# A change to a kernel

A Trainium2 kernel in raw Bass. Each change is traced through the code before it is run; then its result is given, and at the end why.

## The inputs

From the reference program:

~~~python
kernel_name = 'mk_seq_postln_d1_jaxref_r8_c23313'
_drawn_inputs = setup_inputs
def setup_inputs(seed: int=0):
    np.random.seed(seed)
    _w = jnp.asarray
    def _L0_attn_setup():
        import math
        import jax, jax.numpy as jnp
        import numpy as np
        B, C, D = (4, 256, 128)
        DQ = DV = 64
        H = 16
        key = jax.random.key(seed)
        kx, kq, kk, kv, kw = jax.random.split(key, 5)
        x = jax.random.normal(kx, (B, C, D), dtype=jnp.float32)
        Q = jax.random.normal(kq, (DQ, D, H), dtype=jnp.float32) / math.sqrt(D)
        K = jax.random.normal(kk, (DQ, D, H), dtype=jnp.float32) / math.sqrt(D)
        V = jax.random.normal(kv, (DV, D, H), dtype=jnp.float32) / math.sqrt(D)
        W = jax.random.normal(kw, (D, DV, H), dtype=jnp.float32) / math.sqrt(DV)
        return {'x': x, 'Q': Q, 'K': K, 'V': V, 'W': W}
    _L0_attn_in = _L0_attn_setup()
    def _L0_ffn_setup():
        import jax, jax.numpy as jnp
        import numpy as np
        B, T, C, H, E, K = (4, 128, 128, 512, 8, 2)
        key = jax.random.key(seed)
        ks = jax.random.split(key, 5)
        scale = 0.02
        return {'x': jax.random.normal(ks[0], (B, T, C), dtype=jnp.float32), 'Wg': jax.random.normal(ks[1], (C, E), dtype=jnp.float32) * scale, 'W1': jax.random.normal(ks[2], (E, C, H), dtype=jnp.float32) * scale, 'W3': jax.random.normal(ks[3], (E, C, H), dtype=jnp.float32) * scale, 'W2': jax.random.normal(ks[4], (E, H, C), dtype=jnp.float32) * scale}
    _L0_ffn_in = _L0_ffn_setup()
    _d = {'L0_attn_x': _L0_attn_in['x'], 'L0_attn_Q': _L0_attn_in['Q'], 'L0_attn_K': _L0_attn_in['K'], 'L0_attn_V': _L0_attn_in['V'], 'L0_attn_W': _L0_attn_in['W'], 'L0_ffn_Wg': _L0_ffn_in['Wg'], 'L0_ffn_W1': _L0_ffn_in['W1'], 'L0_ffn_W3': _L0_ffn_in['W3'], 'L0_ffn_W2': _L0_ffn_in['W2']}
    _x0 = _d['L0_attn_x']
    _d['L0_attn_x'] = jax.random.normal(jax.random.fold_in(jax.random.key(seed), 1), (32, 256, 128), dtype=_x0.dtype)
    del _x0
    return _d
def setup_inputs(seed=0):
    import zlib
    import numpy as np
    out = dict(_drawn_inputs(seed))
    spreads = {}
    factors = {'L0_attn_Q': 8.0,
     'L0_attn_K': 8.0,
     'L0_ffn_Wg': 7.786,
     'L0_ffn_W1': 6.866,
     'L0_ffn_W3': 6.826,
     'L0_ffn_W2': 6.834}
    for name, (base, spread) in spreads.items():
        noise = np.random.default_rng([zlib.crc32(name.encode()), seed]).standard_normal(out[name].shape)
        drawn = base * np.exp(spread * noise) if base else spread * noise
        out[name] = jnp.asarray(drawn.astype(out[name].dtype))
    for name, factor in factors.items():
        out[name] = (out[name] * factor).astype(out[name].dtype)
    return out
~~~

## The kernel

This version passes the check below. Parts that the changes do not touch are left out, as marked.

~~~python
from contextlib import ExitStack
import concourse.bass as bass
from concourse import mybir
F32 = mybir.dt.float32
F32R = mybir.dt.float32r
BF16 = mybir.dt.bfloat16
I32 = mybir.dt.int32
U32 = mybir.dt.uint32
ALU = mybir.AluOpType
ACT = mybir.ActivationFunctionType
AX = mybir.AxisListType
P = 128
BIG = 1.0e30
EPS = 1e-05
def wait_alone(eng, met, *waits):
    waits = [(s, c if isinstance(c, int) else eng.to_reg(c)) for s, c in waits]
    eng.wait_ge(met, 1)
    for s, c in waits:
        if not isinstance(c, int) or c > 0:
            eng.wait_ge(s, c)
def attention_phase(nc, ctx, keep, xT, x, wq, wk, wv, wz, wg, w1, w3, w2, x1_dram, slot_list):
    NB, C, D = x.shape
    N = NB * C
    E = wg.shape[1]
    F = w1.shape[2]
    GROUPS = 2 * (C // P) * 2
    H, HD = 16, 64
    NP = H // 2
    CHOOSE, ASSIGN, SCATTER = NP - 2, NP, NP
    U_LAG = 2
    UC = 8
    TC = C // P
    TRIPS = NB // 2
    SCALE = 1.0 / P
    RAW = 8
    REGION = N
    def sb(name, shape, dt=F32):
        return ctx.enter_context(nc.sbuf_tensor(name, shape, dt))
    def sem(name):
        return ctx.enter_context(nc.semaphore(name))
# ... lines 41 to 57 left out
    stats = [sb(f"stats{i}", [P, TC, 6]) for i in range(2)]
    mv = [sb(f"mv{i}", [P, TC, 2]) for i in range(2)]
    veps = [sb(f"veps{i}", [P, TC]) for i in range(2)]
    rstd = [sb(f"rstd{i}", [P, TC]) for i in range(2)]
# ... lines 62 to 84 left out
    TILES = table.shape[2]
# ... lines 86 to 101 left out
    x1_cen = [sb(f"x1_cen{i}", [P, TC, D]) for i in range(2)]
    neghalf = sb("neghalf", [P, TC])
    eps = sb("eps", [P, TC])
    ident = keep["ident"]
    mask = sb("mask", [P, 2 * P])
    S = [ctx.enter_context(nc.psum_tensor(f"psS{i}", [P, 1024], F32)) for i in range(2)]
    T = ctx.enter_context(nc.psum_tensor("psT", [P, 512], F32))
    Z = [ctx.enter_context(nc.psum_tensor(f"psZ{i}", [P, 512], F32)) for i in range(2)]
    M = ctx.enter_context(nc.psum_tensor("psM", [P, 512], F32))
    WQK = [S[n // 2][:, n % 2 * 512:n % 2 * 512 + 512] for n in range(4)]
    WVZ = [T[:], Z[0][:], Z[1][:], M[:]]
    SCORES = [[(h * C, C), (2 * C + h * P, P)] for h in range(2)]
    BLOCKS = [[(2 * C + h * P, h * C, 0, 0), (h * C, h * C + P, 0, 1), (h * C + P, 2 * C + h * P, 1, 1)] for h in range(2)]
# ... lines 115 to 168 left out
    def wait(eng, s, count):
        if not isinstance(count, int) or count > 0:
            eng.wait_ge(s, count)
    w_hi, w_lo, count = keep["w_hi"], keep["w_lo"], keep["count"]
    pieces = [(m, e) for m in range(2) for e in range(E)]
    def raw_piece(n):
        n %= RAW
        return w_raw[:, n // 2, (n % 2) * F:(n % 2 + 1) * F]
    class At:
        def __init__(self, i, k, first, last):
            self.i, self.k, self.first, self.last = i, k, first, last
            self.kb, self.hp = k // NP, k % NP
        def pair(self, off):
            return self.i * (2 * NP) + (self.k + off)
        def has(self, off):
            return (not self.first or self.k + off >= 0) and (not self.last or self.k + off < 2 * NP)
        def batch(self, off):
            return self.i * 2 + (self.kb + off)
        def has_batch(self, off):
            return (not self.first or self.kb + off >= 0) and (not self.last or self.kb + off < 2)
        def u_piece(self):
            off = 1 if self.hp >= U_LAG else 0
            if self.has_batch(off) and not (self.first and self.kb + off == 0):
                return off, (self.hp - U_LAG) % UC
            return None
        def has_route(self, hp):
            return self.k % (2 * NP) == hp and not (self.first and self.k < 2 * NP)
        def trip(self):
            return self.i + (self.k // (2 * NP) - 1)
        def hp_of(self, off):
            return (self.k + off) % NP
        def par(self, off):
            return (self.k + off) % 2
        def bpar(self, off):
            return (self.kb + off) % 2
    def trips(eng, step, tail):
        for k in range(2 * NP):
            step(At(0, k, True, False))
        with eng.Fori(1, TRIPS - 1) as i:
            for k in range(2 * NP):
                step(At(i, k, False, False))
        for k in range(2 * NP + tail):
            step(At(TRIPS - 1, k, False, True))
    DRAIN = 2 * NP
    @block.sync
    def _(sp):
        def load_xT(b, j):
            sp.dma_start(xT_raw[j][:], xT[bass.ds(b, 1)].rearrange("b p c -> p (b c)")).then_inc(xt_landed[j], 16)
        load_xT(0, 0)
        for dst, w in ((wk_raw, wk), (wq_raw, wq)):
            sp.dma_start(dst, w).then_inc(wqk_landed, 16)
        for dst, w in ((wv_raw, wv), (wz_raw, wz)):
            sp.dma_start(dst, w).then_inc(wvz_landed, 16)
        def load_x(b, j):
            sp.dma_start(x_res[j][:], x[bass.ds(b, 1)].rearrange("b (t p) d -> p (b t) d", p=P)).then_inc(xr_landed[j], 16)
        def step(at):
            if at.hp != 0:
                return
            if at.has_batch(2):
                wait(sp, xt_split, at.batch(1))
                load_xT(at.batch(2), at.bpar(2))
            if at.has_batch(-1):
                wait(sp, x1_ready, at.batch(0))
                sp.dma_start(x1_dram[bass.ds(at.batch(-1), 1)].rearrange("b (t p) d -> p (b t) d", p=P),
                             x1_cur[at.bpar(-1)][:]).then_inc(x1_stored[at.bpar(-1)], 16)
            if at.has_batch(1):
                wait(sp, r_ready, at.batch(0))
                load_x(at.batch(1), at.bpar(1))
        load_x(0, 0)
        load_xT(1, 1)
        sp.dma_start(wg_sb[:], wg).then_inc(wg_landed, 16)
        trips(sp, step, 1 + NP)
        for j in range(2):
            sp.wait_ge(x1_stored[j], 16 * TRIPS)
    @block.gpsimd
    def _(pool):
# ... lines 245 to 247 left out
        nc.gpsimd.memset(ones_b[:], 1.0).then_inc(consts, 1)
        nc.gpsimd.memset(neghalf[:], -0.5).then_inc(consts, 1)
        nc.gpsimd.memset(eps[:], EPS).then_inc(consts, 1)
        pool.wait_ge(consts, 6)
        nc.gpsimd.affine_select(out=ident[:], in_=ident[:], compare_op=ALU.not_equal, fill=1.0, base=0,
# ... lines 253 to 270 left out
        def load_piece(n):
            m, e = pieces[n]
            pool.dma_start(raw_piece(n), (w1, w3)[m][e]).then_inc(f_landed[n % RAW], 16)
        def split_piece(n):
            m, e = pieces[n]
            pool.wait_ge(f_hi_done, n + 1)
            nc.gpsimd.tensor_tensor(w_lo[m][:, e], raw_piece(n), w_hi[m][:, e].bitcast(F32), ALU.subtract).then_inc(f_ready, 1)
            if n + RAW < len(pieces):
                pool.wait_ge(f_ready, n + 1)
                load_piece(n + RAW)
        def written(t, g):
            return t * (GROUPS * 16) + (g + 1) * 16
        def advance(t):
            pool.wait_ge(lists_written, written(t, 0))
            places = entry[:, :, 0:2].bitcast(I32)
            nc.gpsimd.tensor_tensor(places, places, entry_step[:], ALU.add).then_inc(entry_next, 1)
        def scatter(t, g):
            wait_alone(pool, consts, (entry_ready, t + 1), (lists_written, written(t, g)))
            nc.gpsimd.indirect_dma_start(out=slot_list, out_offset=bass.IndirectOffsetOnAxis(ap=slot_u[:, g:g + 1], axis=0),
                                         in_=entry[:, g], in_offset=None).then_inc(lists_written, 16)
        def scale(at):
            n = at.pair(0)
            j = at.par(0)
            pool.wait_ge(rinv_done, n + 1)
            for c, (o, w) in enumerate(SCORES[0]):
                p = p_sb[j][:, o:o + 2 * w].rearrange("p (h k) -> p h k", h=2)
                last = nc.gpsimd.tensor_tensor(p, p, rinv[j][:, :, c:c + 1].to_broadcast([P, 2, w]), ALU.mult)
            last.then_inc(p_scaled, 1)
        def split(b, j, n_trip):
            pool.wait_ge(xt_landed[j], n_trip)
            wait(pool, scores_done, (b - 1) * NP)
            wait(pool, u_done, (b - 1) * UC)
            pool.wait_ge(xt_hi_done, b + 1)
            nc.gpsimd.tensor_tensor(xT_lo[j][:], xT_raw[j][:], xT_hi[j][:].bitcast(F32), ALU.subtract).then_inc(xt_split, 1)
        def step(at):
# ... lines 306 to 308 left out
            if at.has(0):
                scale(at)
            if at.has_route(CHOOSE):
                advance(at.trip())
# ... lines 313 to 316 left out
            if at.hp == 2 and at.has_batch(-1):
# ... lines 318 to 320 left out
                if not (at.first and at.kb < 3):
                    wait(pool, x1_stored[j], at.i * 16 + ((at.kb - 1) // 2) * 16)
                nc.gpsimd.tensor_tensor(veps[j][:], mv[j][:, :, 1], eps[:], ALU.add).then_inc(veps_done, 1)
                pool.wait_ge(veps_done, b + 1)
                nc.gpsimd.tensor_tensor(rstd[j][:], veps[j][:], neghalf[:], ALU.pow).then_inc(rstd_done, 1)
                pool.wait_ge(rstd_done, b + 1)
                nc.gpsimd.tensor_tensor(x1_cen[j][:], r_sb[j][:], mv[j][:, :, 0:1].to_broadcast([P, TC, D]),
                                        ALU.subtract).then_inc(cen_done, 1)
                pool.wait_ge(cen_done, b + 1)
                nc.gpsimd.tensor_tensor(x1_cur[j][:], x1_cen[j][:], rstd[j][:].unsqueeze(2).to_broadcast([P, TC, D]),
                                        ALU.mult).then_inc(x1_ready, 1)
        for n in range(RAW):
            load_piece(n)
# ... lines 334 to 343 left out
    def _(act):
        def w_high(ready, products, hi, scale):
            act.wait_ge(ready, 1)
            for q, product in enumerate(products):
                nc.scalar.activation(hi[:, q * 512:q * 512 + 512], product, ACT.Copy, scale=scale).then_inc(w_hi_done, 1)
        def t_high(at, off):
            n = at.pair(off)
            act.wait_ge(t_done, n + 1)
            wait(act, scores_done, n - 1)
            nc.scalar.activation(t_hi[at.par(off)][:], T[:], ACT.Copy).then_inc(t_hi_done, 1)
        def xt_high(b, j, n_trip):
            act.wait_ge(xt_landed[j], n_trip)
            wait(act, scores_done, (b - 1) * NP)
            wait(act, u_done, (b - 1) * UC)
            nc.scalar.activation(xT_hi[j][:], xT_raw[j][:], ACT.Copy).then_inc(xt_hi_done, 1)
        def u_copy(b, j, c):
            act.wait_ge(u_done, b * UC + (c + 1))
            if c == 0:
                wait(act, z_step, (b - 1) * NP)
            t, quarter = c % 2, c // 2
            nc.scalar.activation(u_sb[j][:, t, quarter * 512:quarter * 512 + 512], M[:], ACT.Copy).then_inc(u_evac, 1)
        def step(at):
            if at.has(1):
                t_high(at, 1)
            if at.has(0):
# ... lines 369 to 372 left out
                for c in range(2):
                    act.wait_ge(max_done, n * 4 + (c * 2 + 2))
                    for h in range(2):
                        o, w = SCORES[h][c]
                        nc.scalar.activation(p_sb[j][:, o:o + w], S[j][:, o:o + w], ACT.Exp, bias=nmax[j][:, h, c:c + 1],
                                             scale=-1.0, accum_out=rsum[j][:, h, c:c + 1]).then_inc(p_ready, 1)
            if at.first and 2 * at.k < len(pieces):
                for n in (2 * at.k, 2 * at.k + 1):
# ... lines 381 to 405 left out
    def _(dve):
        def w_low(products, hi, lo, scale, before):
            for q, product in enumerate(products):
                cols = slice(q * 512, q * 512 + 512)
                dve.wait_ge(w_hi_done, before + q + 1)
                nc.vector.scalar_tensor_tensor(out=lo[:, cols], in0=product, scalar=scale, in1=hi[:, cols].bitcast(F32),
                                               op0=ALU.mult, op1=ALU.subtract).then_inc(w_ready, 1)
        def t_low(at, off):
            j = at.par(off)
            dve.wait_ge(t_hi_done, at.pair(off + 1))
            nc.vector.tensor_tensor(t_lo[j][:], T[:], t_hi[j][:].bitcast(F32), ALU.subtract).then_inc(t_split, 1)
        w_low(WQK, wqk_hi, wqk_lo, -SCALE, 0)
        w_low(WVZ, wvz_hi, wvz_lo, 1.0 / H, 4)
        def step(at):
            if at.has(0):
# ... lines 421 to 423 left out
                for c in range(2):
                    for h in range(2):
                        o, w = SCORES[h][c]
                        s_ap = S[j][:, o:o + w]
                        nc.vector.tensor_tensor_reduce(out=s_ap, in0=s_ap, in1=mask[:, 2 * P - w:], scale=1.0, scalar=3.0e38,
                                                       op0=ALU.add, op1=ALU.min, accum_out=nmax[j][:, h, c:c + 1]).then_inc(max_done, 1)
            if at.has(1):
                t_low(at, 1)
# ... lines 432 to 443 left out
            if at.hp == 2 and at.has_batch(-1):
# ... lines 445 to 448 left out
                nc.vector.tensor_tensor(r_sb[j][:], Z[j][:, 0:TC * D].rearrange("p (t d) -> p t d", t=TC), x_res[j][:],
                                        ALU.add).then_inc(r_ready, 1)
                dve.wait_ge(r_ready, b + 1)
                for t in range(TC):
                    last = nc.vector.bn_stats(stats[j][:, t], r_sb[j][:, t])
                last.then_inc(bn_done, 1)
                wait_alone(dve, consts, (bn_done, b + 1))
                for t in range(TC):
                    last = nc.vector.bn_aggr(mv[j][:, t], stats[j][:, t])
                last.then_inc(stats_done, 1)
            if at.hp == 5 and at.has_batch(-1):
# ... lines 460 to 467 left out
        STEPS = 16
        def choose(t):
            n = [0]
            def link(ins):
                n[0] += 1
                ins.then_inc(route_step, 1)
                dve.wait_ge(route_step, t * STEPS + n[0])
            def first_of(values, c):
                link(nc.vector.tensor_reduce(top[:, c], values[:], AX.X, ALU.max))
                link(nc.vector.tensor_tensor(eq[:], values[:], top[:, c].unsqueeze(2).to_broadcast([P, T4, E]), ALU.is_equal))
                link(nc.vector.tensor_tensor(lg2[:] if c else eq[:], eq[:], desc[:], ALU.mult))
                link(nc.vector.tensor_reduce(rank[:], (lg2 if c else eq)[:], AX.X, ALU.max))
                link(nc.vector.tensor_tensor(onehot[:, :, c], (lg2 if c else eq)[:],
                                             rank[:].unsqueeze(2).to_broadcast([P, T4, E]), ALU.is_equal))
            dve.wait_ge(lg_ready, t * 2 + 2)
            wait(dve, place_ready, t)
            first_of(lg, 0)
            link(nc.vector.scalar_tensor_tensor(out=lg2[:], in0=onehot[:, :, 0], scalar=-BIG, in1=lg[:], op0=ALU.mult, op1=ALU.add))
            first_of(lg2, 1)
            nc.vector.tensor_copy(onehot_b[:], onehot[:]).then_inc(onehot_ready, 1)
# ... lines 488 to 490 left out
        def assign(t, prefix):
            n = [11]
            def link(ins):
                n[0] += 1
                ins.then_inc(route_step, 1)
                dve.wait_ge(route_step, t * STEPS + n[0])
            counts = prefix[:, 0:(GROUPS + 1) * E].rearrange("p (g e) -> p g e", e=E)
            dve.wait_ge(prefix_done, t + 1)
            dve.wait_ge(entry_next, t + 1)
            link(nc.vector.tensor_tensor(place[:], counts[:, 0:GROUPS], count[:].unsqueeze(1).to_broadcast([P, GROUPS, E]), ALU.add))
            link(nc.vector.tensor_tensor(place[:], place[:], onehot[:].rearrange("p t c e -> p (t c) e"), ALU.mult))
            nc.vector.tensor_tensor(count[:], count[:], counts[:, GROUPS], ALU.add).then_inc(place_ready, 1)
            link(nc.vector.tensor_reduce(slot_f[:], place[:], AX.X, ALU.add))
            nc.vector.tensor_copy(slot_u[:], slot_f[:])
            dve.wait_ge(egap_ready, t + 1)
            link(nc.vector.tensor_scalar(egap1[:], egap[:], 1.0, None, ALU.add))
            w = entry[:].rearrange("p (t c) w -> p t c w", c=2)[:, :, :, 2].bitcast(F32)
            link(nc.vector.reciprocal(w[:, :, 0], egap1[:]))
            nc.vector.tensor_tensor(w[:, :, 1], w[:, :, 0], egap[:], ALU.mult).then_inc(entry_ready, 1)
            assert n[0] == STEPS
        def make_table():
            n = [0]
            def link(ins):
                n[0] += 1
                ins.then_inc(table_step, 1)
                dve.wait_ge(table_step, n[0])
# ... lines 517 to 519 left out
            link(nc.vector.tensor_tensor(used[:], count[:], region_f[:], ALU.subtract))
            link(nc.vector.tensor_scalar(used_i[:], used[:], float(P - 1), None, ALU.add))
            link(nc.vector.tensor_scalar(tiles_i[:], used_i[:], P.bit_length() - 1, None, ALU.logical_shift_right))
            link(nc.vector.tensor_copy(tiles[:], tiles_i[:]))
            link(nc.vector.tensor_copy(upto[0][:], tiles[:]))
            for k, d in enumerate((1, 2, 4)):
                a, b = upto[k % 2], upto[(k + 1) % 2]
                nc.vector.tensor_copy(b[:, 0:d], a[:, 0:d])
                link(nc.vector.tensor_tensor(b[:, d:E], a[:, d:E], a[:, 0:E - d], ALU.add))
            total = upto[1]
            link(nc.vector.tensor_scalar(jump[:], tiles[:], -float(P), float(REGION), ALU.mult, ALU.add))
            link(nc.vector.tensor_copy(tile_n[:], tile_i[:]))
            link(nc.vector.tensor_tensor(past[:], tile_n[:].unsqueeze(2).to_broadcast([P, TILES, E]),
                                         total[:].unsqueeze(1).to_broadcast([P, TILES, E]), ALU.is_ge))
            nc.vector.tensor_reduce(expert_f[:], past[:], AX.X, ALU.add)
            link(nc.vector.tensor_tensor(past_j[:], past[:], jump[:].unsqueeze(1).to_broadcast([P, TILES, E]), ALU.mult))
            link(nc.vector.tensor_reduce(row_f[:], past_j[:], AX.X, ALU.add))
            link(nc.vector.scalar_tensor_tensor(out=row_g[:], in0=tile_n[:], scalar=float(P), in1=row_f[:], op0=ALU.mult, op1=ALU.add))
            nc.vector.tensor_scalar(table[:, 0], row_g[:], float(E * REGION), None, ALU.min)
            nc.vector.tensor_scalar(table[:, 1], expert_f[:], float(E - 1), None, ALU.min)
# ... lines 540 to 547 left out
    def _(pe):
        def project(at, off):
            n = at.pair(off)
            cols = slice(at.hp_of(off) * P, at.hp_of(off) * P + P)
            b_off = (at.k + off) // NP - at.kb
            if at.hp_of(off) == 0:
# ... lines 554 to 556 left out
            for h in range(2):
                out = T[:, h * C:h * C + C]
                cols = slice((2 * at.hp_of(off) + h) * D, (2 * at.hp_of(off) + h + 1) * D)
                nc.tensor.matmul(out, wqk_hi[:, cols], xT_hi[j][:], start=True, stop=False)
                nc.tensor.matmul(out, wqk_hi[:, cols], xT_lo[j][:], start=False, stop=False)
# ... lines 562 to 576 left out
        def transpose_p(at, off):
            n = at.pair(off)
            j = at.par(off)
            pe.wait_ge(p_scaled, n + 1)
            for h in range(2):
                for o, oT, _, _ in BLOCKS[h]:
                    last = nc.tensor.transpose(S[j][:, oT:oT + P], p_sb[j][:, o:o + P], ident[:])
            last.then_inc(pT_done, 1)
        def values(at, off):
# ... lines 586 to 597 left out
            for h in range(2):
                cols = slice((2 * hp + h) * D, (2 * hp + h + 1) * D)
                for _, oT, tk, t in BLOCKS[h]:
                    last = nc.tensor.matmul(Z[jb][:, t * D:t * D + D], pT_sb[j][:, oT:oT + P], u_sb[jb][:, tk, cols], start=(hp == 0 and h == 0 and t == 0),
                                            stop=(hp == NP - 1 and h == 1), skip_group_check=True)
            last.then_inc(z_step, 1)
        def u_chunk(b, j, c):
            wait(pe, u_evac, b * UC + c)
            pe.wait_ge(xt_split, b + 1)
            t, quarter = c % 2, c // 2
            cols = slice(quarter * 512, quarter * 512 + 512)
            rows = slice(t * P, t * P + P)
            nc.tensor.matmul(M[:], xT_hi[j][:, rows], wvz_hi[:, cols], start=True, stop=False)
            nc.tensor.matmul(M[:], xT_lo[j][:, rows], wvz_hi[:, cols], start=False, stop=False)
            nc.tensor.matmul(M[:], xT_hi[j][:, rows], wvz_lo[:, cols], start=False, stop=True).then_inc(u_done, 1)
# ... lines 613 to 630 left out
            if at.has_route(ASSIGN):
                pe.wait_ge(onehot_ready, at.trip() + 1)
                aux = Z[at.bpar(0)]
                oh = onehot_b[:].rearrange("p t c e -> p (t c) e")
                nc.tensor.matmul(aux[:, 0:GROUPS * E], tri[:], oh.rearrange("p g e -> p (g e)"), start=True, stop=False,
                                 skip_group_check=True)
                for g in range(GROUPS):
                    last = nc.tensor.matmul(aux[:, (g + 1) * E:(GROUPS + 1) * E].rearrange("p (g e) -> p g e", e=E), ones_b[:],
                                            oh[:, g:g + 1].to_broadcast([P, GROUPS - g, E]), start=False,
                                            stop=(g == GROUPS - 1), skip_group_check=True)
                last.then_inc(prefix_done, 1)
            if at.has(-1):
                transpose_p(at, -1)
            if at.has(-2):
                values(at, -2)
            if at.u_piece():
                off, c = at.u_piece()
                u_chunk(at.batch(off), at.bpar(off), c)
        pe.wait_ge(consts, 9)
        for landed, done, products, left, right in ((wqk_landed, wqk_done, WQK, wk_raw, wq_raw),
                                                    (wvz_landed, wvz_done, WVZ, wv_raw, wz_raw)):
            pe.wait_ge(landed, 32)
            for h in range(H):
                last = nc.tensor.matmul(products[h // 4][:, h % 4 * D:h % 4 * D + D], left[:, h], right[:, h], start=True, stop=True)
            last.then_inc(done, 1)
        pe.wait_ge(wg_landed, 16)
        pe.wait_ge(w_ready, 8)
        project(At(0, 0, True, False), 0)
        for c in range(UC):
            u_chunk(0, 0, c)
        trips(pe, step, DRAIN)
def experts_phase(nc, ctx, keep, x1, slot_list, y, x1_all):
    w1_hi, w3_hi = keep["w_hi"]
    w1_lo, w3_lo = keep["w_lo"]
    w2 = keep["w2"]
    table, ident = keep["table"], keep["ident"]
    E, F = w1_hi.shape[1:]
    N = x1.shape[0] * x1.shape[1]
    D = x1.shape[2]
    A = F // P
    REGION = N
    RING = 8
    LAG = 5
    TILES = table.shape[2]
    TRIP = 2 * RING
    TRIPS = (TILES + RING) // TRIP
    assert TRIPS * TRIP == TILES + RING
    def sb(name, shape, dt=F32):
        return ctx.enter_context(nc.sbuf_tensor(name, shape, dt))
    def ps(name):
        return ctx.enter_context(nc.psum_tensor(name, [P, 512], F32))
    def sem(name):
        return ctx.enter_context(nc.semaphore(name))
    entry = [sb(f"slots{i}", [P, 3], U32) for i in range(RING)]
    xg = [sb(f"xg{i}", [P, D]) for i in range(RING)]
    xg_hi = [sb(f"xg_hi{i}", [P, P], F32R) for i in range(RING)]
    xg_lo = [sb(f"xg_lo{i}", [P, P], F32R) for i in range(RING)]
    gate = [sb(f"gate{i}", [P, F]) for i in range(2)]
    hid = [sb(f"hid{i}", [P, F]) for i in range(2)]
    hidT_sb = [sb(f"hidT_sb{i}", [P, F]) for i in range(2)]
    y_sb = [sb(f"y_sb{i}", [P, D]) for i in range(RING)]
    H1 = [ps(f"psH1{i}") for i in range(2)]
    H3 = [ps(f"psH3{i}") for i in range(2)]
    XT, HT, YO = ps("psXT"), ps("psHT"), ps("psYO")
    one = sb("one", [P, 1])
    one_silu = sb("one_silu", [P, 1])
    consts = sem("consts2")
    silu_loaded = sem("silu_loaded")
    x1_landed = sem("x1_landed")
    slots_landed = [sem(f"slots_landed{i}") for i in range(RING)]
    x_gathered = [sem(f"x_gathered{i}") for i in range(RING)]
    xT_done = sem("xT_done")
    xT_hi_done = sem("xT_hi_done")
    xT_split = sem("xT_split")
    up_done = sem("up_done")
    gate_done = sem("gate_done")
    hid_ready = sem("hid_ready")
    hidT_done = sem("hidT_done")
    hidT_evac = sem("hidT_evac")
    down_done = sem("down_done")
    y_ready = sem("y_ready")
    y_stored = sem("y_stored")
    block = ctx.enter_context(nc.Block())
    def wait(eng, s, value):
        if not isinstance(value, int) or value > 0:
            eng.wait_ge(s, value)
    class At:
        def __init__(self, i, k, first, last):
            self.i, self.k, self.first, self.last = i, k, first, last
        def tile(self, off):
            return self.i * TRIP + (self.k + off - RING)
        def has(self, off):
            return (not self.first or self.k + off >= RING) and (not self.last or self.k + off < TRIP)
        def ring(self, off, n=RING):
            return (self.k + off) % n
        def use(self, off):
            return self.i * 2 + ((self.k + off) // RING - 1)
    def trips(eng, step, tail=RING):
        for k in range(RING, TRIP):
            step(At(0, k, True, False))
        for k in range(TRIP):
            step(At(1, k, False, False))
        with eng.Fori(2, TRIPS - 1) as i:
            for k in range(TRIP):
                step(At(i, k, False, False))
        for k in range(TRIP + tail):
            step(At(TRIPS - 1, k, False, True))
    @block.sync
    def _(sp):
        def load_slots(at, off):
            r = at.ring(off)
            wait(sp, y_stored, (at.tile(off) - RING + 1) * 16)
            row = sp.value_load(table[0:1, 0, bass.ds(at.tile(off), 1)], min_val=0, max_val=E * REGION)
            sp.dma_start(entry[r][:], slot_list[bass.ds(row, P)]).then_inc(slots_landed[r], 16)
        trips(sp, lambda at: at.has(0) and load_slots(at, 0), 0)
        sp.wait_ge(x1_landed, 16 * 4)
    @block.gpsimd
    def _(pool):
        nc.gpsimd.memset(one[:], 1.0).then_inc(consts, 1)
        pool.wait_ge(consts, 1)
        def step(at):
            if at.has(-LAG):
                r = at.ring(-LAG)
                wait_alone(pool, consts, (y_ready, at.tile(1 - LAG)), (y_stored, at.tile(-LAG) * 16))
                nc.gpsimd.indirect_dma_start(out=y, out_offset=bass.IndirectOffsetOnAxis(ap=entry[r][:, 1:2], axis=0),
                                             in_=y_sb[r][:], in_offset=None).then_inc(y_stored, 16)
            if at.has(0):
                r = at.ring(0)
                wait_alone(pool, consts, (slots_landed[r], at.use(0) * 16 + 16), (xT_done, at.tile(0) - RING + 1))
                nc.gpsimd.indirect_dma_start(out=xg[r][:], out_offset=None, in_=x1.rearrange("b c d -> (b c) d"),
                                             in_offset=bass.IndirectOffsetOnAxis(ap=entry[r][:, 0:1], axis=0)
                                             ).then_inc(x_gathered[r], 16)
        trips(pool, step)
        pool.wait_ge(y_stored, TILES * 16)
    @block.scalar
    def _(act):
        def x_high(at, off):
            act.wait_ge(xT_done, at.tile(off + 1))
            wait(act, up_done, at.tile(off) - RING + 1)
            nc.scalar.activation(xg_hi[at.ring(off)][:], XT[:, 0:P], ACT.Copy).then_inc(xT_hi_done, 1)
        def step(at):
            if at.has(1):
                x_high(at, 1)
            if at.has(0):
                j = at.ring(0, 2)
                act.wait_ge(up_done, at.tile(1))
                wait(act, hid_ready, at.tile(-1))
                nc.scalar.activation(gate[j][:], H1[j][:], ACT.Silu).then_inc(gate_done, 1)
            if at.has(-2):
                act.wait_ge(down_done, at.tile(-1))
                wait(act, y_stored, (at.tile(-2) - RING + 1) * 16)
                r = at.ring(-2)
                nc.scalar.activation(y_sb[r][:], YO[:, 0:D], ACT.Copy, scale=entry[r][:, 2:3].bitcast(F32)).then_inc(y_ready, 1)
            if at.has(-1):
                j = at.ring(-1, 2)
                act.wait_ge(hidT_done, at.tile(0))
                wait(act, down_done, at.tile(-2))
                nc.scalar.activation(hidT_sb[j][:], HT[:], ACT.Copy).then_inc(hidT_evac, 1)
        act.wait_ge(consts, 1)
        nc.scalar.activation(one_silu[:], one[:], ACT.Silu).then_inc(silu_loaded, 1)
        x1_tiles = x1.rearrange("b (t p) d -> p (b t) d", p=P)
        quarter = N // P // 4
        for n in range(4):
            part = slice(n * quarter, (n + 1) * quarter)
            act.dma_start(x1_all[:, part], x1_tiles[:, part]).then_inc(x1_landed, 16)
        x_high(At(0, RING, True, False), 0)
        trips(act, step)
    @block.vector
    def _(dve):
        def x_low(at, off):
            r = at.ring(off)
            dve.wait_ge(xT_hi_done, at.tile(off + 1))
            nc.vector.tensor_tensor(xg_lo[r][:], XT[:, 0:P], xg_hi[r][:].bitcast(F32), ALU.subtract).then_inc(xT_split, 1)
        def step(at):
            if at.has(1):
                x_low(at, 1)
            if at.has(0):
                j = at.ring(0, 2)
                dve.wait_ge(gate_done, at.tile(1))
                wait(dve, hidT_done, at.tile(-1))
                nc.vector.tensor_tensor(hid[j][:], H3[j][:], gate[j][:], ALU.mult).then_inc(hid_ready, 1)
        x_low(At(0, RING, True, False), 0)
        trips(dve, step)
    @block.tensor
    def _(pe):
        def transpose_x(at, off):
            r = at.ring(off)
            pe.wait_ge(x_gathered[r], at.use(off) * 16 + 16)
            wait(pe, xT_split, at.tile(off))
            nc.tensor.transpose(XT[:, 0:P], xg[r][:], ident[:]).then_inc(xT_done, 1)
        def expert(at, off):
            return pe.value_load(table[0:1, 1, bass.ds(at.tile(off), 1)], min_val=0, max_val=E - 1)
        def up(at, e):
            j, r = at.ring(0, 2), at.ring(0)
            e = bass.ds(e, 1)
            pe.wait_ge(xT_split, at.tile(1))
            wait(pe, hid_ready, at.tile(-1))
            for out, hi, lo in ((H1[j], w1_hi, w1_lo), (H3[j], w3_hi, w3_lo)):
                w_h, w_l = (w[:, e].rearrange("p e f -> p (e f)") for w in (hi, lo))
                nc.tensor.matmul(out[:], xg_hi[r][:], w_h, start=True, stop=False)
                nc.tensor.matmul(out[:], xg_lo[r][:], w_h, start=False, stop=False)
                last = nc.tensor.matmul(out[:], xg_hi[r][:], w_l, start=False, stop=True)
            last.then_inc(up_done, 1)
        def transpose_hid(at, off):
            j = at.ring(off, 2)
            pe.wait_ge(hid_ready, at.tile(off + 1))
            wait(pe, hidT_evac, at.tile(off))
            for a in range(A):
                last = nc.tensor.transpose(HT[:, a * P:a * P + P], hid[j][:, a * P:a * P + P], ident[:])
            last.then_inc(hidT_done, 1)
        def down(at, off, e):
            j = at.ring(off, 2)
            e = bass.ds(e, 1)
            pe.wait_ge(hidT_evac, at.tile(off + 1))
            wait(pe, y_ready, at.tile(off))
            w = w2[:, e].rearrange("p e f -> p (e f)")
            for a in range(A):
                last = nc.tensor.matmul(YO[:, 0:D], hidT_sb[j][:, a * P:a * P + P], w[:, a * D:a * D + D],
                                        start=(a == 0), stop=(a == A - 1))
            last.then_inc(down_done, 1)
        experts = {}
        def step(at):
            if at.k == 0:
                experts.clear()
                for off in (-2, -1):
                    if at.has(off):
                        experts[off] = expert(at, off)
            if at.has(0):
                experts[at.k] = expert(at, 0)
                up(at, experts[at.k])
            if at.has(1):
                transpose_x(at, 1)
            if at.has(-2):
                down(at, -2, experts[at.k - 2])
            if at.has(-1):
                transpose_hid(at, -1)
        transpose_x(At(0, RING, True, False), 0)
        trips(pe, step)
def finish_phase(nc, ctx, x1_all, y, out):
    NB, C, D = out.shape
    N = NB * C
    TB = 4
    STEPS = N // (P * TB)
    def sb(name, shape, dt=F32):
        return ctx.enter_context(nc.sbuf_tensor(name, shape, dt))
    def sem(name):
        return ctx.enter_context(nc.semaphore(name))
    R = 4
    ya = [sb(f"ya{i}", [P, TB, D]) for i in range(R)]
    yb = [sb(f"yb{i}", [P, TB, D]) for i in range(R)]
    s1 = [sb(f"s1{i}", [P, TB, D]) for i in range(2)]
    s2 = [sb(f"s2{i}", [P, TB, D]) for i in range(2)]
    st = [sb(f"st{i}", [P, TB, 6]) for i in range(2)]
    mv = [sb(f"mv2{i}", [P, TB, 2]) for i in range(2)]
    ve = [sb(f"ve{i}", [P, TB]) for i in range(2)]
    rs = [sb(f"rs{i}", [P, TB]) for i in range(2)]
    nm = [sb(f"nm{i}", [P, TB]) for i in range(2)]
    o = [sb(f"o{i}", [P, TB, D]) for i in range(R)]
    neghalf = sb("neghalf2", [P, TB])
    eps = sb("eps2", [P, TB])
    consts = sem("consts3")
    landed = [sem(f"landed{i}") for i in range(R)]
    sum1 = sem("sum1")
    sum2 = sem("sum2")
    st_done = sem("st_done")
    mv_done = sem("mv_done")
    ve_done = sem("ve_done")
    rs_done = sem("rs_done")
    o_ready = sem("o_ready")
    nm_done = sem("nm_done")
    stored = [sem(f"stored{i}") for i in range(R)]
    block = ctx.enter_context(nc.Block())
    def rows(a, n):
        return a[n * P * TB:(n + 1) * P * TB].rearrange("(t p) d -> p t d", p=P)
    of = out.rearrange("b c d -> (b c) d")
    @block.sync
    def _(sp):
        for n in range(STEPS):
            r = n % R
            if n >= R:
                sp.wait_ge(sum2, n - R + 1)
            sp.dma_start(ya[r][:], rows(y, n)).then_inc(landed[r], 16)
            sp.dma_start(yb[r][:], rows(y[N:2 * N], n)).then_inc(landed[r], 16)
    @block.vector
    def _(dve):
        def shift(n):
            j = n % 2
            dve.wait_ge(rs_done, n + 1)
            nc.vector.scalar_tensor_tensor(out=nm[j][:], in0=mv[j][:, :, 0], scalar=-1.0, in1=rs[j][:], op0=ALU.mult,
                                           op1=ALU.mult).then_inc(nm_done, 1)
        for n in range(STEPS):
            r, j = n % R, n % 2
            dve.wait_ge(sum1, n + 1)
            if n >= 2:
                dve.wait_ge(o_ready, n - 1)
            nc.vector.tensor_tensor(s2[j][:], s1[j][:], yb[r][:], ALU.add).then_inc(sum2, 1)
            dve.wait_ge(sum2, n + 1)
            for t in range(TB):
                last = nc.vector.bn_stats(st[j][:, t], s2[j][:, t])
            last.then_inc(st_done, 1)
            dve.wait_ge(st_done, n + 1)
            for t in range(TB):
                last = nc.vector.bn_aggr(mv[j][:, t], st[j][:, t])
            last.then_inc(mv_done, 1)
            if n:
                shift(n - 1)
        shift(STEPS - 1)
    @block.gpsimd
    def _(pool):
        nc.gpsimd.memset(neghalf[:], -0.5).then_inc(consts, 1)
        nc.gpsimd.memset(eps[:], EPS).then_inc(consts, 1)
        pool.wait_ge(consts, 2)
        def first_sum(n):
            r, j = n % R, n % 2
            pool.wait_ge(landed[r], n // R * 32 + 32)
            if n >= 2:
                pool.wait_ge(sum2, n - 1)
            nc.gpsimd.tensor_tensor(s1[j][:], x1_all[:, n * TB:(n + 1) * TB], ya[r][:], ALU.add).then_inc(sum1, 1)
        first_sum(0)
        for n in range(STEPS):
            j = n % 2
            if n + 1 < STEPS:
                first_sum(n + 1)
            pool.wait_ge(mv_done, n + 1)
            nc.gpsimd.tensor_tensor(ve[j][:], mv[j][:, :, 1], eps[:], ALU.add).then_inc(ve_done, 1)
            pool.wait_ge(ve_done, n + 1)
            nc.gpsimd.tensor_tensor(rs[j][:], ve[j][:], neghalf[:], ALU.pow).then_inc(rs_done, 1)
    @block.scalar
    def _(act):
        for n in range(STEPS):
            r, j = n % R, n % 2
            act.wait_ge(nm_done, n + 1)
            if n >= R:
                act.wait_ge(stored[r], n // R * 16)
            for t in range(TB):
                last = nc.scalar.activation(o[r][:, t], s2[j][:, t], ACT.Identity, bias=nm[j][:, t:t + 1], scale=rs[j][:, t:t + 1])
            last.then_inc(o_ready, 1)
            act.wait_ge(o_ready, n + 1)
            act.dma_start(rows(of, n), o[r][:]).then_inc(stored[r], 16)
        for r in range(R):
            act.wait_ge(stored[r], (STEPS - 1 - r) // R * 16 + 16)
def program(nc, xT, x, wq, wk, wv, wz, wg, w1, w3, w2, out):
    NB, C, D = x.shape
    N = NB * C
    E, _, F = w1.shape
    x1 = nc.dram_tensor("x1", [NB, C, D], F32).ap()
    slot_list = nc.dram_tensor("slot_list", [E * N + P, 3], U32).ap()
    y = nc.dram_tensor("y", [2 * N + E * N + P, D], F32).ap()
    with ExitStack() as ctx:
        def sb(name, shape, dt=F32):
            return ctx.enter_context(nc.sbuf_tensor(name, shape, dt))
        keep = {
            "w_hi": [sb(f"f{n}_hi", [P, E, F], F32R) for n in range(2)],
            "w_lo": [sb(f"f{n}_lo", [P, E, F], F32R) for n in range(2)],
            "w2": sb("f2", [P, E, F]),
            "count": sb("count", [P, E]),
            "ident": sb("ident", [P, P]),
            "table": sb("table", [P, 2, 2 * N // P + E], I32),
        }
        with ExitStack() as inner:
            attention_phase(nc, inner, keep, xT, x, wq, wk, wv, wz, wg, w1, w3, w2, x1, slot_list)
        x1_all = sb("x1_all", [P, N // P, D])
        with ExitStack() as inner:
            experts_phase(nc, inner, keep, x1, slot_list, y, x1_all)
        with ExitStack() as inner:
            finish_phase(nc, inner, x1_all, y, out)
def kernel(**inputs):
    import numpy as _np
    import concourse.bacc as _bacc
    from concourse import mybir as _mybir
    from concourse.bass_utils import run_bass_kernel_spmd as _run
    x = _np.asarray(inputs["L0_attn_x"])
    lay = {
        "xT": x.transpose(0, 2, 1),
        "x": x,
        "wq": _np.asarray(inputs["L0_attn_Q"]).transpose(0, 2, 1),
        "wk": _np.asarray(inputs["L0_attn_K"]).transpose(0, 2, 1),
        "wv": _np.asarray(inputs["L0_attn_V"]).transpose(0, 2, 1),
        "wz": _np.asarray(inputs["L0_attn_W"]).transpose(1, 2, 0),
        "wg": _np.asarray(inputs["L0_ffn_Wg"]),
        "w1": _np.asarray(inputs["L0_ffn_W1"]),
        "w3": _np.asarray(inputs["L0_ffn_W3"]),
        "w2": _np.asarray(inputs["L0_ffn_W2"]),
    }
    nc = _bacc.Bacc("TRN2", target_bir_lowering=False, num_devices=1)
    arrays, args = {}, []
    for name, a in lay.items():
        a = _np.ascontiguousarray(a)
        arrays[f"in_{name}"] = a
        args.append(nc.dram_tensor(f"in_{name}", a.shape, _mybir.dt.from_np(a.dtype), kind="ExternalInput").ap())
    out = nc.dram_tensor("out_0", x.shape, _mybir.dt.float32, kind="ExternalOutput").ap()
    program(nc, *args, out)
    r = _run(nc, [arrays], core_ids=[0])
    return r.results[0]["out_0"]
~~~

## The check

Each version is built for the chip and then run in the instruction-level simulator with its race detector on. The run must end, and the outputs must be finite and agree with the reference within bounds. A version can fail by a data race, a semaphore race, a deadlock, NaN or inf, wrong values, a read of memory that it has not written, or a refusal by the build. The simulator fills memory that was never written with NaN and refuses most reads of bytes that still belong to an earlier tile.

## Change 1, to the kernel above

~~~diff
--- before.py
+++ after.py
@@ -743,6 +743,11 @@
             row = sp.value_load(table[0:1, 0, bass.ds(at.tile(off), 1)], min_val=0, max_val=E * REGION)
             sp.dma_start(entry[r][:], slot_list[bass.ds(row, P)]).then_inc(slots_landed[r], 16)
         trips(sp, lambda at: at.has(0) and load_slots(at, 0), 0)
+        x1_tiles = x1.rearrange("b (t p) d -> p (b t) d", p=P)
+        quarter = N // P // 4
+        for n in range(4):
+            part = slice(n * quarter, (n + 1) * quarter)
+            sp.dma_start(x1_all[:, part], x1_tiles[:, part]).then_inc(x1_landed, 16)
         sp.wait_ge(x1_landed, 16 * 4)
     @block.gpsimd
     def _(pool):
@@ -788,11 +793,6 @@
                 nc.scalar.activation(hidT_sb[j][:], HT[:], ACT.Copy).then_inc(hidT_evac, 1)
         act.wait_ge(consts, 1)
         nc.scalar.activation(one_silu[:], one[:], ACT.Silu).then_inc(silu_loaded, 1)
-        x1_tiles = x1.rearrange("b (t p) d -> p (b t) d", p=P)
-        quarter = N // P // 4
-        for n in range(4):
-            part = slice(n * quarter, (n + 1) * quarter)
-            act.dma_start(x1_all[:, part], x1_tiles[:, part]).then_inc(x1_landed, 16)
         x_high(At(0, RING, True, False), 0)
         trips(act, step)
     @block.vector
@@ -878,13 +878,13 @@
     R = 4
     ya = [sb(f"ya{i}", [P, TB, D]) for i in range(R)]
     yb = [sb(f"yb{i}", [P, TB, D]) for i in range(R)]
-    s1 = [sb(f"s1{i}", [P, TB, D]) for i in range(2)]
-    s2 = [sb(f"s2{i}", [P, TB, D]) for i in range(2)]
-    st = [sb(f"st{i}", [P, TB, 6]) for i in range(2)]
-    mv = [sb(f"mv2{i}", [P, TB, 2]) for i in range(2)]
-    ve = [sb(f"ve{i}", [P, TB]) for i in range(2)]
-    rs = [sb(f"rs{i}", [P, TB]) for i in range(2)]
-    nm = [sb(f"nm{i}", [P, TB]) for i in range(2)]
+    s1 = [sb(f"s1{i}", [P, TB, D]) for i in range(R)]
+    s2 = [sb(f"s2{i}", [P, TB, D]) for i in range(R)]
+    st = [sb(f"st{i}", [P, TB, 6]) for i in range(R)]
+    mv = [sb(f"mv2{i}", [P, TB, 2]) for i in range(R)]
+    ve = [sb(f"ve{i}", [P, TB]) for i in range(R)]
+    rs = [sb(f"rs{i}", [P, TB]) for i in range(R)]
+    nm = [sb(f"nm{i}", [P, TB]) for i in range(R)]
     o = [sb(f"o{i}", [P, TB, D]) for i in range(R)]
     neghalf = sb("neghalf2", [P, TB])
     eps = sb("eps2", [P, TB])
@@ -914,23 +914,23 @@
     @block.vector
     def _(dve):
         def shift(n):
-            j = n % 2
+            r = n % R
             dve.wait_ge(rs_done, n + 1)
-            nc.vector.scalar_tensor_tensor(out=nm[j][:], in0=mv[j][:, :, 0], scalar=-1.0, in1=rs[j][:], op0=ALU.mult,
+            nc.vector.scalar_tensor_tensor(out=nm[r][:], in0=mv[r][:, :, 0], scalar=-1.0, in1=rs[r][:], op0=ALU.mult,
                                            op1=ALU.mult).then_inc(nm_done, 1)
         for n in range(STEPS):
-            r, j = n % R, n % 2
+            r = n % R
             dve.wait_ge(sum1, n + 1)
-            if n >= 2:
-                dve.wait_ge(o_ready, n - 1)
-            nc.vector.tensor_tensor(s2[j][:], s1[j][:], yb[r][:], ALU.add).then_inc(sum2, 1)
+            if n >= R:
+                dve.wait_ge(o_ready, n - R + 1)
+            nc.vector.tensor_tensor(s2[r][:], s1[r][:], yb[r][:], ALU.add).then_inc(sum2, 1)
             dve.wait_ge(sum2, n + 1)
             for t in range(TB):
-                last = nc.vector.bn_stats(st[j][:, t], s2[j][:, t])
+                last = nc.vector.bn_stats(st[r][:, t], s2[r][:, t])
             last.then_inc(st_done, 1)
             dve.wait_ge(st_done, n + 1)
             for t in range(TB):
-                last = nc.vector.bn_aggr(mv[j][:, t], st[j][:, t])
+                last = nc.vector.bn_aggr(mv[r][:, t], st[r][:, t])
             last.then_inc(mv_done, 1)
             if n:
                 shift(n - 1)
@@ -941,29 +941,29 @@
         nc.gpsimd.memset(eps[:], EPS).then_inc(consts, 1)
         pool.wait_ge(consts, 2)
         def first_sum(n):
-            r, j = n % R, n % 2
+            r = n % R
             pool.wait_ge(landed[r], n // R * 32 + 32)
-            if n >= 2:
-                pool.wait_ge(sum2, n - 1)
-            nc.gpsimd.tensor_tensor(s1[j][:], x1_all[:, n * TB:(n + 1) * TB], ya[r][:], ALU.add).then_inc(sum1, 1)
+            if n >= R:
+                pool.wait_ge(sum2, n - R + 1)
+            nc.gpsimd.tensor_tensor(s1[r][:], x1_all[:, n * TB:(n + 1) * TB], ya[r][:], ALU.add).then_inc(sum1, 1)
         first_sum(0)
         for n in range(STEPS):
-            j = n % 2
+            r = n % R
             if n + 1 < STEPS:
                 first_sum(n + 1)
             pool.wait_ge(mv_done, n + 1)
-            nc.gpsimd.tensor_tensor(ve[j][:], mv[j][:, :, 1], eps[:], ALU.add).then_inc(ve_done, 1)
+            nc.gpsimd.tensor_tensor(ve[r][:], mv[r][:, :, 1], eps[:], ALU.add).then_inc(ve_done, 1)
             pool.wait_ge(ve_done, n + 1)
-            nc.gpsimd.tensor_tensor(rs[j][:], ve[j][:], neghalf[:], ALU.pow).then_inc(rs_done, 1)
+            nc.gpsimd.tensor_tensor(rs[r][:], ve[r][:], neghalf[:], ALU.pow).then_inc(rs_done, 1)
     @block.scalar
     def _(act):
         for n in range(STEPS):
-            r, j = n % R, n % 2
+            r = n % R
             act.wait_ge(nm_done, n + 1)
             if n >= R:
                 act.wait_ge(stored[r], n // R * 16)
             for t in range(TB):
-                last = nc.scalar.activation(o[r][:, t], s2[j][:, t], ACT.Identity, bias=nm[j][:, t:t + 1], scale=rs[j][:, t:t + 1])
+                last = nc.scalar.activation(o[r][:, t], s2[r][:, t], ACT.Identity, bias=nm[r][:, t:t + 1], scale=rs[r][:, t:t + 1])
             last.then_inc(o_ready, 1)
             act.wait_ge(o_ready, n + 1)
             act.dma_start(rows(of, n), o[r][:]).then_inc(stored[r], 16)
~~~

### Trace

1. The hunks, in order.
   - Hunk 1 (experts `sync`): adds `x1_tiles`, `quarter` and four `sp.dma_start(x1_all[:, part], …)` with `x1_landed` +16 each, after `trips(sp, …)` and before `sp.wait_ge(x1_landed, 16 * 4)`.
   - Hunk 2 (experts `scalar`): removes the same four DMAs from the ACT queue, between the Silu preload and `x_high`.
   - Hunk 3 (finish allocations): `s1, s2, st, mv, ve, rs, nm` go from 2 buffers to R = 4.
   - Hunk 4 (finish `vector`): `j = n % 2` becomes `r = n % R`; the wait `n >= 2: o_ready >= n - 1` becomes `n >= R: o_ready >= n - R + 1`.
   - Hunk 5 (finish `gpsimd`): the same index change; `sum2 >= n - 1` becomes `sum2 >= n - R + 1`.
   - Hunk 5 also (finish `scalar`): `s2`, `nm`, `rs` are indexed by r.

2. Hunk 1, names. `N`, `P`, `x1`, `x1_all` and `x1_landed` are all in scope in `experts_phase`. N = 32 * 256 = 8192, so N // P = 64 and `quarter` = 16. The parts are 0:16, 16:32, 32:48 and 48:64, covering all of `x1_all`, which is [128, 64, 128]. Source and destination shapes are [128, 16, 128], fp32 on both sides, with no cast. SP is an HWDGE queue, which may carry a plain load.

3. Does a later reader of `x1_all` see the data? The reader is `first_sum` in the finish phase, after the experts block. Nothing in the experts phase reads `x1_all`. SP itself waits for `x1_landed` at 64 after issuing all four DMAs. The semaphore receives exactly 4 * 16 = 64, so 64 means all four landed; this is the full-count case that the Trainium skill's DMA page requires. SP cannot leave its program in the block before then. The finish phase has its own `nc.Block()`, entered after the experts context closes. SP's wait for `x1_landed` at 64 was on SP before as well. Closed by `sp.wait_ge(x1_landed, 16 * 4)`.

4. Can the source x1 be incomplete? It is stored in the attention phase, whose SP ends with `sp.wait_ge(x1_stored[j], 16 * TRIPS)` for both j. Each j has 16 stores of 16. The gathers on `gpsimd` read the same x1, and reads do not conflict. Closed by that wait.

5. Could the new position stall the slots loop? The four DMAs come after the whole `trips(sp, …)`, so no `load_slots` waits behind them. Each `load_slots` waits `y_stored`, which Pool produces without any dependence on `x1_landed`. No wait in the phase other than SP's last one names `x1_landed`. No cycle.

6. Hunk 2, the ACT side after removal. ACT runs `act.wait_ge(consts, 1)`, then the Silu, then `x_high(At(0, RING, True, False), 0)`, which waits `xT_done >= 1`. PE reaches that through its first `transpose_x`. The removed DMAs had no wait of their own, so no wait goes missing. ACT's variables `x1_tiles`, `quarter` and `part` are not used below.

7. Hunk 3, space. The added bytes per partition are 4 * 2048 for `s1` and `s2`, plus two each of 96, 32, 16, 16 and 16: about 8.5 KiB before padding. In the finish phase the kept buffers are 32 + 32 + 16 KiB of weights and some 1.6 KiB of small ones, and `x1_all` is 32 KiB. `ya`, `yb`, `s1`, `s2` and `o` are five rings of 8 KiB, 40 KiB. The total is near 155 KiB, well under about 208 KiB usable. New names such as `s12`, `mv22` and `nm3` do not repeat a printed name.

8. STEPS = 8192 / 512 = 16. Each of the seven rings has to be checked for reuse at distance 4. Start with `s1[r]`: Pool writes it at n and DVE read it at n - 4. At n = 4 the wait is `sum2 >= 1`, meaning DVE's add of tile 0 is complete. At n = 15 it is `sum2 >= 12`, tile 11 complete. The slots match: 15 % 4 = 11 % 4 = 3. Closed by `pool.wait_ge(sum2, n - R + 1)`.

9. `s2[r]`: DVE writes it at n; readers at n - 4 are the four ACT activations and DVE's own `bn_stats`. At n = 4, `o_ready >= 1` means ACT's last activation of tile 0 is complete. ACT is strict FIFO and the increment is on the last of the four. `bn_stats` of tile 0 was awaited by `st_done >= 1`. At n = 15 the wait is `o_ready >= 12`, tile 11. Closed by `dve.wait_ge(o_ready, n - R + 1)`.

10. Is `nm[r]` overwritten too early, since `shift(n - 1)` has no `o_ready` wait? `shift(4)` writes `nm[0]` and runs in iteration 5, after `o_ready >= 2`, so ACT has finished tiles 0 and 1. Reuse needs only tile 0. `shift(3)` in iteration 4 is the first use of `nm[3]`. The last, `shift(15)`, follows iteration 15 with `o_ready >= 12`; `nm[3]` was last read for tile 11, the twelfth tile. Exactly enough. Closed.

11. `mv[r]`: `bn_aggr(n)` writes; readers at n - 4 are Pool's `ve` add and DVE's `shift(n - 4)`. At n = 4, `shift(0)` ran in iteration 1 after `rs_done >= 1`; Pool raises `rs_done` only after `pool.wait_ge(ve_done, n + 1)`, so the `ve` add is complete. `shift(0)` itself completed before ACT passed `nm_done >= 1`, and ACT's `o_ready >= 1` was awaited by DVE at n = 4. Closed.

12. `st[r]`: `bn_stats(4)` overwrites what `bn_aggr(0)` read. `mv_done >= 1` was needed by Pool before `rs_done` reached 1, which `shift(0)` awaited. Closed. Read after write is kept by `st_done >= n + 1`.

13. `ve[r]` and `rs[r]` on Pool. At n = 4 Pool waits `mv_done >= 5`. That increment comes from DVE iteration 4, which had awaited `o_ready >= 1`; ACT's read of `rs[0]` is therefore complete, and `shift(0)` read it before that. The pow of tile 0, reader of `ve[0]`, completed as `rs_done >= 1`, awaited by DVE in iteration 1. At n = 15, `mv_done >= 16` follows `o_ready >= 12`, covering tile 11. Closed.

14. `ya`, `yb`, `o` and their semaphores are unchanged. Does the looser `first_sum` disturb `landed`? SP reloads slot r for n only after `sum2 >= n - 3`, which implies Pool's `landed[r]` wait and both adds of tile n - 4 are over. At n = 4 no increment towards 64 can meet the wait for 32. Closed.

15. Index consistency of one tile: at n = 6, Pool writes `s1[2]`, DVE writes `s2[2]`, `st[2]` and `mv[2]`, Pool writes `ve[2]` and `rs[2]`, `shift(6)` uses r = 2, and ACT reads `s2[2]`, `nm[2]` and `rs[2]`. No use of `j` remains in these bodies.

16. Deadlock in the finish phase? DVE at n needs ACT tile n - 4, which needs `shift(n - 4)` from iteration n - 3. Pool's `first_sum(n + 1)` needs `sum2 >= n - 2`, an earlier DVE add. DVE's `shift(n - 1)` in iteration n needs Pool's iteration n - 1, whose `first_sum(n)` precedes it and waits on nothing later. All dependencies point backwards. No cycle.

17. Weighing: the riskiest new access is the final `shift(15)` write of `nm[3]` without its own wait, held by `o_ready >= 12` from iteration 15; next is the moved load of `x1_all`, held by SP's wait for 64. No fault was met in the printed lines, and none of the omitted bodies is touched. The forecast is that the version passes.

Verdict before the run: it passes the check (chance of passing: 96 in 100).

### Result

The version passed the check.

## Why change 1 passed

A near version failed with a data race:

~~~text
RaceCondition: Single-core race (core 0)
WRITE(rs0) without proper synchronization with prior op READ(rs0) which is Activation instruction #2186, but this WRITE is only synchronized with Activation instructions through #2185.
Prior Instruction I-11677 : ACT Activation wait:S[nm_done]>=1 out=[dt.float32@o0_set:[[512, 128], [1, 128]]] in=[dt.float32@s20_set:[[512, 128], [1, 128]], dt.float32@nm0_set:[[4, 128], [1, 1]], dt.float32@rs0_set:[[4, 128], [1, 1]], 0] func=ActivationFunctionType.Identity 
[cut]
~~~

From that version to this one (the hunks that bear on the fault; one other is left out):

~~~diff
--- before.py
+++ after.py
@@ -881,9 +881,9 @@
     s1 = [sb(f"s1{i}", [P, TB, D]) for i in range(R)]
     s2 = [sb(f"s2{i}", [P, TB, D]) for i in range(R)]
-    st = [sb(f"st{i}", [P, TB, 6]) for i in range(2)]
-    mv = [sb(f"mv2{i}", [P, TB, 2]) for i in range(2)]
-    ve = [sb(f"ve{i}", [P, TB]) for i in range(2)]
-    rs = [sb(f"rs{i}", [P, TB]) for i in range(2)]
-    nm = [sb(f"nm{i}", [P, TB]) for i in range(2)]
+    st = [sb(f"st{i}", [P, TB, 6]) for i in range(R)]
+    mv = [sb(f"mv2{i}", [P, TB, 2]) for i in range(R)]
+    ve = [sb(f"ve{i}", [P, TB]) for i in range(R)]
+    rs = [sb(f"rs{i}", [P, TB]) for i in range(R)]
+    nm = [sb(f"nm{i}", [P, TB]) for i in range(R)]
     o = [sb(f"o{i}", [P, TB, D]) for i in range(R)]
     neghalf = sb("neghalf2", [P, TB])
@@ -915,10 +915,10 @@
     def _(dve):
         def shift(n):
-            j = n % 2
+            r = n % R
             dve.wait_ge(rs_done, n + 1)
-            nc.vector.scalar_tensor_tensor(out=nm[j][:], in0=mv[j][:, :, 0], scalar=-1.0, in1=rs[j][:], op0=ALU.mult,
+            nc.vector.scalar_tensor_tensor(out=nm[r][:], in0=mv[r][:, :, 0], scalar=-1.0, in1=rs[r][:], op0=ALU.mult,
                                            op1=ALU.mult).then_inc(nm_done, 1)
         for n in range(STEPS):
-            r, j = n % R, n % 2
+            r = n % R
             dve.wait_ge(sum1, n + 1)
             if n >= R:
@@ -949,20 +949,20 @@
         first_sum(0)
         for n in range(STEPS):
-            j = n % 2
+            r = n % R
             if n + 1 < STEPS:
                 first_sum(n + 1)
             pool.wait_ge(mv_done, n + 1)
-            nc.gpsimd.tensor_tensor(ve[j][:], mv[j][:, :, 1], eps[:], ALU.add).then_inc(ve_done, 1)
+            nc.gpsimd.tensor_tensor(ve[r][:], mv[r][:, :, 1], eps[:], ALU.add).then_inc(ve_done, 1)
             pool.wait_ge(ve_done, n + 1)
-            nc.gpsimd.tensor_tensor(rs[j][:], ve[j][:], neghalf[:], ALU.pow).then_inc(rs_done, 1)
+            nc.gpsimd.tensor_tensor(rs[r][:], ve[r][:], neghalf[:], ALU.pow).then_inc(rs_done, 1)
     @block.scalar
     def _(act):
         for n in range(STEPS):
-            r, j = n % R, n % 2
+            r = n % R
             act.wait_ge(nm_done, n + 1)
             if n >= R:
                 act.wait_ge(stored[r], n // R * 16)
             for t in range(TB):
-                last = nc.scalar.activation(o[r][:, t], s2[r][:, t], ACT.Identity, bias=nm[j][:, t:t + 1], scale=rs[j][:, t:t + 1])
+                last = nc.scalar.activation(o[r][:, t], s2[r][:, t], ACT.Identity, bias=nm[r][:, t:t + 1], scale=rs[r][:, t:t + 1])
             last.then_inc(o_ready, 1)
             act.wait_ge(o_ready, n + 1)
~~~

The easiest place to break is the pow into `rs[r]` on Pool, because Pool has no wait on ACT's reads. Its only guard is a chain: `pool.wait_ge(mv_done, n + 1)` follows DVE's iteration n, and that iteration has passed `dve.wait_ge(o_ready, n - R + 1)`. The chain therefore proves that ACT is done with tile n - 4. With R buffers, tile n - 4 is the last user of the slot, so the distances agree. For n = 4 the wait is `o_ready >= 1` for tile 0, and for n = 15 it is `o_ready >= 12` for tile 11.

The near version had the same loose wait, but `rs` had two buffers indexed by `j`. Pool's pow of tile 2 writes `rs0` while no `o_ready` wait has run, since `n >= R` first holds at 4. The message names an unordered WRITE of `rs0` against ACT's read. That read waits `nm_done>=1` and writes `o0`, so it belongs to tile 0. The writer's line is cut off, but the pow is the only printed instruction that writes `rs`. Tile 2 is the first to write `rs0` again, and at tile 4 the wait `o_ready >= 1` already covers tile 0. In the original kernel `dve.wait_ge(o_ready, n - 1)` protected the two buffers.

The deciding rule, from the code and the message, is that the reuse distance must not be shorter than the distance the wait proves.

The trace in hindsight. The forecast was right. Step 13 decided it: it followed Pool's write of `rs[0]` through `mv_done` back to `o_ready`, the pair that the near version's message names. Step 10 did the same for `nm`, whose write has no `o_ready` wait of its own.

Step 7 is false in "about 8.5 KiB before padding": the growth is 8192 + 192 + 64 + 96 = 8544 bytes, or 8.34 KiB. The total of about 154 KiB still leaves ample room. Step 5 is too wide in "Each `load_slots` waits `y_stored`": for tiles 0 to 7 the count is not positive and the wait is skipped, which does not change its conclusion.

Step 3 rested on the builder's ordering between the two `nc.Block()` scopes, which is not printed. The result settles the moved `x1_all` loads and the new ring distances for the simulator only; no run on a chip is shown.

To carry over. When a wait is loosened from a distance of two tiles to R, check that every buffer guarded only through that wait, including ones another engine writes, is also R deep and indexed by `n % R`.
